# Edge stage: scanning the segment flags in place from the shared table, and keeping the row numbers for the per-edge one-hot in PSUM

A Trainium2 kernel in raw Bass, reviewed for correctness before it was run.

## The reference

~~~python
import numpy as np
import jax
import jax.numpy as jnp
def _softmax(x, axis=-1):
    return jax.nn.softmax(x, axis=axis)
def _gelu(x):
    return jax.nn.gelu(x, approximate=True)
def _silu(x):
    return jax.nn.silu(x)
def _sigmoid(x):
    return jax.nn.sigmoid(x)
def _layernorm(x, axis=-1, eps=1e-05):
    m = jnp.mean(x, axis=axis, keepdims=True)
    v = jnp.var(x, axis=axis, keepdims=True)
    return (x - m) / jnp.sqrt(v + eps)
def _scatter_add(tgt, idx, src, axis=0):
    return tgt.at[idx].add(src)
def _segment_sum(src, seg, n):
    return jax.ops.segment_sum(src, seg, n)
kernel_name = 'mk_gnn_preln_d1_gnn_r8_7d2c9c'
def setup_inputs(seed: int=0):
    np.random.seed(seed)
    _w = jnp.asarray
    def _rec_inputs():
        import jax
        import jax.numpy as jnp
        _gk = jax.random.key(seed)
        x = -0.000202 + 1 * jax.random.normal(jax.random.fold_in(_gk, 1), (6250, 128), jnp.float32)
        src = jax.random.randint(jax.random.fold_in(_gk, 2), (100000,), 0, 6250, jnp.int32)
        dst = jnp.minimum((6250 * jax.random.uniform(jax.random.fold_in(_gk, 3), (100000,)) ** 2.0).astype(jnp.int32), 49999)
        _o = jnp.argsort(dst, stable=True)
        src = src[_o]
        dst = dst[_o]
        edge_type_8 = jax.random.randint(jax.random.fold_in(_gk, 12), (100000,), 0, 8, jnp.int32)
        node_type_8 = jax.random.randint(jax.random.fold_in(_gk, 13), (6250,), 0, 8, jnp.int32)
        return (x, src, dst, edge_type_8, node_type_8)
    x, src, dst, edge_type_8, node_type_8 = _rec_inputs()
    def _L0_gnn_setup():
        import jax, jax.numpy as jnp
        import numpy as np
        N = 6250
        E = 50000
        HID = 128
        H = 8
        HS = HID // H
        TN = 8
        R = 8
        L = 2
        OUT = 128
        EPS = 1e-05
        SQRT_D = float(np.sqrt(HS))
        def typed_linear(x, types, W):
            out = jnp.zeros((x.shape[0], W.shape[-1]), x.dtype)
            for t in range(W.shape[0]):
                out = out + jnp.where((types == t)[:, None], x @ W[t], 0.0)
            return out
        def rel_apply(h, etype, W):
            out = jnp.zeros_like(h)
            for r in range(W.shape[1]):
                out = out + jnp.where((etype == r)[:, None, None], jnp.einsum('ehi,hio->eho', h, W[:, r]), 0.0)
            return out
        def gt_layer(x, src, dst, ntype, etype, Wk, Wq, Wv, Wa, pri, Watt, Wmsg, skip, g, b):
            n = x.shape[0]
            k = typed_linear(x, ntype, Wk).reshape(n, H, HS)
            q = typed_linear(x, ntype, Wq).reshape(n, H, HS)
            v = typed_linear(x, ntype, Wv).reshape(n, H, HS)
            k_j, q_i, v_j = (k[src], q[dst], v[src])
            kw = rel_apply(k_j, etype, Watt)
            a = (kw * q_i).sum(-1) * pri[:, etype].T / SQRT_D
            amax = jax.ops.segment_max(a, dst, num_segments=n)
            ex = jnp.exp(a - amax[dst])
            den = jax.ops.segment_sum(ex, dst, num_segments=n)
            alpha = ex / (den[dst] + 1e-16)
            m = rel_apply(v_j, etype, Wmsg)
            agg = jax.ops.segment_sum(alpha[..., None] * m, dst, num_segments=n)
            out = jax.nn.silu(typed_linear(agg.reshape(n, HID), ntype, Wa))
            al = jax.nn.sigmoid(skip[ntype])[:, None]
            out = out * al + x * (1.0 - al)
            mu = out.mean(-1, keepdims=True)
            var = ((out - mu) ** 2).mean(-1, keepdims=True)
            return (out - mu) / jnp.sqrt(var + EPS) * g + b
        key = jax.random.key(seed)
        ks = jax.random.split(key, 12)
        s = 1.0 / np.sqrt(HID)
        sh = 1.0 / np.sqrt(HS)
        return {'x': jax.random.normal(ks[0], (N, HID), jnp.float32), 'edge_index': jax.random.randint(ks[1], (2, E), 0, N, dtype=jnp.int32), 'ntype': jax.random.randint(ks[2], (N,), 0, TN, dtype=jnp.int32), 'etype': jax.random.randint(ks[3], (E,), 0, R, dtype=jnp.int32), 'Wk': jax.random.normal(ks[4], (L, TN, HID, HID), jnp.float32) * s, 'Wq': jax.random.normal(ks[5], (L, TN, HID, HID), jnp.float32) * s, 'Wv': jax.random.normal(ks[6], (L, TN, HID, HID), jnp.float32) * s, 'Wa': jax.random.normal(ks[7], (L, TN, HID, HID), jnp.float32) * s, 'pri': jnp.ones((L, H, R), jnp.float32), 'Watt': jax.random.normal(ks[8], (L, H, R, HS, HS), jnp.float32) * sh, 'Wmsg': jax.random.normal(ks[9], (L, H, R, HS, HS), jnp.float32) * sh, 'skip': jnp.ones((L, TN), jnp.float32), 'ln_g': jnp.ones((L, HID), jnp.float32), 'ln_b': jnp.zeros((L, HID), jnp.float32), 'Wff': jax.random.normal(ks[10], (HID, OUT), jnp.float32) * s, 'bff': jnp.zeros((OUT,), jnp.float32)}
    _L0_gnn_all = _L0_gnn_setup()
    _L0_gnn_in = {k: v for k, v in _L0_gnn_all.items() if k in ('Wk', 'Wq', 'Wv', 'Wa', 'pri', 'Watt', 'Wmsg', 'skip', 'ln_g', 'ln_b', 'Wff', 'bff')}
    del _L0_gnn_all
    return {'x': x, 'src': src, 'dst': dst, 'edge_type_8': edge_type_8, 'node_type_8': node_type_8, 'L0_gnn_Wk': _L0_gnn_in['Wk'], 'L0_gnn_Wq': _L0_gnn_in['Wq'], 'L0_gnn_Wv': _L0_gnn_in['Wv'], 'L0_gnn_Wa': _L0_gnn_in['Wa'], 'L0_gnn_pri': _L0_gnn_in['pri'], 'L0_gnn_Watt': _L0_gnn_in['Watt'], 'L0_gnn_Wmsg': _L0_gnn_in['Wmsg'], 'L0_gnn_skip': _L0_gnn_in['skip'], 'L0_gnn_ln_g': _L0_gnn_in['ln_g'], 'L0_gnn_ln_b': _L0_gnn_in['ln_b'], 'L0_gnn_Wff': _L0_gnn_in['Wff'], 'L0_gnn_bff': _L0_gnn_in['bff']}
def reference(x, src, dst, edge_type_8, node_type_8, L0_gnn_Wk, L0_gnn_Wq, L0_gnn_Wv, L0_gnn_Wa, L0_gnn_pri, L0_gnn_Watt, L0_gnn_Wmsg, L0_gnn_skip, L0_gnn_ln_g, L0_gnn_ln_b, L0_gnn_Wff, L0_gnn_bff):
    import jax
    import jax.numpy as jnp
    def _L0_gnn_ref(x, edge_index, ntype, etype, Wk, Wq, Wv, Wa, pri, Watt, Wmsg, skip, ln_g, ln_b, Wff, bff):
        import jax, jax.numpy as jnp
        import numpy as np
        N = 6250
        E = 50000
        HID = 128
        H = 8
        HS = HID // H
        TN = 8
        R = 8
        L = 2
        OUT = 128
        EPS = 1e-05
        SQRT_D = float(np.sqrt(HS))
        def typed_linear(x, types, W):
            out = jnp.zeros((x.shape[0], W.shape[-1]), x.dtype)
            for t in range(W.shape[0]):
                out = out + jnp.where((types == t)[:, None], x @ W[t], 0.0)
            return out
        def rel_apply(h, etype, W):
            out = jnp.zeros_like(h)
            for r in range(W.shape[1]):
                out = out + jnp.where((etype == r)[:, None, None], jnp.einsum('ehi,hio->eho', h, W[:, r]), 0.0)
            return out
        def gt_layer(x, src, dst, ntype, etype, Wk, Wq, Wv, Wa, pri, Watt, Wmsg, skip, g, b):
            n = x.shape[0]
            k = typed_linear(x, ntype, Wk).reshape(n, H, HS)
            q = typed_linear(x, ntype, Wq).reshape(n, H, HS)
            v = typed_linear(x, ntype, Wv).reshape(n, H, HS)
            k_j, q_i, v_j = (k[src], q[dst], v[src])
            kw = rel_apply(k_j, etype, Watt)
            a = (kw * q_i).sum(-1) * pri[:, etype].T / SQRT_D
            amax = jax.ops.segment_max(a, dst, num_segments=n)
            ex = jnp.exp(a - amax[dst])
            den = jax.ops.segment_sum(ex, dst, num_segments=n)
            alpha = ex / (den[dst] + 1e-16)
            m = rel_apply(v_j, etype, Wmsg)
            agg = jax.ops.segment_sum(alpha[..., None] * m, dst, num_segments=n)
            out = jax.nn.silu(typed_linear(agg.reshape(n, HID), ntype, Wa))
            al = jax.nn.sigmoid(skip[ntype])[:, None]
            out = out * al + x * (1.0 - al)
            mu = out.mean(-1, keepdims=True)
            var = ((out - mu) ** 2).mean(-1, keepdims=True)
            return (out - mu) / jnp.sqrt(var + EPS) * g + b
        src, dst = (edge_index[0], edge_index[1])
        emb = x
        for l in range(L):
            emb = gt_layer(emb, src, dst, ntype, etype, Wk[l], Wq[l], Wv[l], Wa[l], pri[l], Watt[l], Wmsg[l], skip[l], ln_g[l], ln_b[l])
        return emb @ Wff + bff
    edge_index = jnp.stack([src, dst])
    h = jnp.maximum(_layernorm(x, axis=-1), 0.0)
    x = x + _L0_gnn_ref(h, edge_index, node_type_8, edge_type_8, L0_gnn_Wk, L0_gnn_Wq, L0_gnn_Wv, L0_gnn_Wa, L0_gnn_pri, L0_gnn_Watt, L0_gnn_Wmsg, L0_gnn_skip, L0_gnn_ln_g, L0_gnn_ln_b, L0_gnn_Wff, L0_gnn_bff)
    return x
_drawn_inputs = setup_inputs
def setup_inputs(seed=0):
    import zlib
    import numpy as np
    out = dict(_drawn_inputs(seed))
    spreads = {'L0_gnn_pri': (1.0, 0.2),
     'L0_gnn_skip': (1.0, 0.2),
     'L0_gnn_ln_g': (1.0, 0.2),
     'L0_gnn_ln_b': (0.0, 0.1),
     'L0_gnn_bff': (0.0, 0.1)}
    factors = {}
    for name, (base, spread) in spreads.items():
        noise = np.random.default_rng([zlib.crc32(name.encode()), seed]).standard_normal(out[name].shape)
        drawn = base * np.exp(spread * noise) if base else spread * noise
        out[name] = jnp.asarray(drawn.astype(out[name].dtype))
    for name, factor in factors.items():
        out[name] = (out[name] * factor).astype(out[name].dtype)
    return out
~~~

## The kernel before

This version passed the check below.

Parts that the change does not touch are left out, as marked.

~~~python
import concourse.bass as bass
from concourse import mybir
from contextlib import ExitStack
F32 = mybir.dt.float32
BF16 = mybir.dt.bfloat16
I32 = mybir.dt.int32
ALU = mybir.AluOpType
ACT = mybir.ActivationFunctionType
AX = mybir.AxisListType
P = 128
N = 6250
E = 100000
D = 128
H = 8
HS = D // H
TN = 8
R = 8
L = 2
NT = 50
NP = NT * P
TT = N // P + TN
AWAY = 1e6
G = 14
GH = G * H
B = 56
U = 3
T = B * G
EP = T * P
Q = 112
K7 = T // Q
W = K7 * P
NB = 16
BIG = 1e30
EPS = 1e-5
NOWHERE = 200
# ... lines 36 to 44 left out
def constants(nc, sb, sem, weights):
# ... lines 46 to 63 left out
    with nc.sbuf_tensor("iota_i", [P, P], I32) as iota_i, nc.Block() as block:
        @block.gpsimd
        def _(pool):
            g = nc.gpsimd
            g.memset(c["ones"][:, :], 1.0).then_inc(made, 1)
            g.iota(iota_i[:, :], [[1, P]], base=0, channel_multiplier=0).then_inc(made, 1)
            g.iota(c["number_i"][:, :], [[0, 1]], base=0, channel_multiplier=1).then_inc(made, 1)
# ... lines 71 to 86 left out
        def _(dve):
            dve.wait_ge(made, 9)
            nc.vector.tensor_copy(c["number"][:, :], c["number_i"][:, :]).then_inc(copied, 1)
            nc.vector.tensor_copy(c["row"][:, :], iota_i[:, :]).then_inc(copied, 1)
            nc.vector.tensor_copy(c["type_iota"][:, :], iota_i[:, 0:TN]).then_inc(copied, 1)
            nc.vector.tensor_reduce(c["head_of_row"][:, :],
# ... lines 93 to 101 left out
def edge_lists(nc, c, sem, x, ntype, dst, src, etype, edge_dst, edge_key, unsorted, tab, scratch, weights):
    full = E // W
    rest = E - full * W
    EVEN = 96
    s = Signals(sem, "lists")
    with ExitStack() as st:
        sb = lambda n, sh, d=F32: st.enter_context(nc.sbuf_tensor(n, sh, d))
        pb = lambda n, sh: st.enter_context(nc.psum_tensor(n, sh, F32))
# ... lines 110 to 126 left out
        with nc.Block() as block:
# ... lines 128 to 234 left out
            def _(pe):
# ... lines 236 to 240 left out
                t.matmul(ps_before[:, 0:TN * NT], c["before"][:, :], kinds, start=True, stop=True)
                t.matmul(ps_all[:, 0:TN * NT], c["ones"][:, :], kinds, start=True, stop=True).then_inc(s["pe"], 1)
                pe.wait_ge(s["ready"], 3)
                for i in range(NT):
# ... lines 245 to 270 left out
def edge_sort(nc, c, sem, edge_dst, edge_key, unsorted, slots):
    s = Signals(sem, "sort")
    C1, C2 = 10, 6
    with ExitStack() as st:
        sb = lambda n, sh, d=F32: st.enter_context(nc.sbuf_tensor(f"s_{n}", sh, d))
# ... lines 276 to 281 left out
        ps = st.enter_context(nc.psum_tensor("s_ps", [P, P], F32))
        ps1 = st.enter_context(nc.psum_tensor("s_ps1", [P, 1], F32))
# ... lines 284 to 289 left out
        with nc.Block() as block:
# ... lines 291 to 303 left out
            def _(dve):
# ... lines 305 to 313 left out
                with where_unsorted(dve):
# ... lines 315 to 320 left out
                    with dve.Fori(0, T) as t:
# ... lines 322 to 333 left out
                        then(v.tensor_copy(number[:, bass.ds(t, 1)], rank[:, :]))
                        then(v.tensor_tensor(total[:, :], total[:, :], held[:, :], ALU.add), wait=False)
                    then = chain(4 + T * C1)
                    dve.wait_ge(s["loaded"], 48)
# ... lines 338 to 353 left out
            def _(pe):
                with where_unsorted(pe):
                    with pe.Fori(0, T) as t:
                        pe.wait_ge(s["dv"], t * C1 + 7)
                        nc.tensor.matmul(ps[:, :], c["ones"][:, :], diag[:, :], start=True, stop=True).then_inc(s["pe"], 1)
                    pe.wait_ge(s["dv"], 4 + T * C1 + 1)
                    nc.tensor.matmul(ps1[:, :], c["before"][:, :], run[:, NT - 1:NT], start=True, stop=True).then_inc(s["pe"], 1)
            @block.gpsimd
            def _(pool):
# ... lines 363 to 366 left out
                with where_unsorted(pool):
                    pool.wait_ge(s["slots"], 16)
                    ready()
                    with pool.Fori(0, T) as t:
# ... lines 371 to 374 left out
                        ready()
                        g.indirect_dma_start(out=slots[:, :], out_offset=at(idx), in_=total[:, :], in_offset=None).then_inc(s["put"], 16)
                        pool.wait_ge(s["put"], (t + 1) * 16)
                        ready()
# ... lines 379 to 394 left out
def edge_tables(nc, c, sem, x, edge_dst, edge_key, tab, scratch):
    s = Signals(sem, "tables")
    with ExitStack() as st:
        sb = lambda n, sh, d=F32: st.enter_context(nc.sbuf_tensor(n, sh, d))
# ... lines 399 to 406 left out
        HOTS = 4
        ROUNDS = B // HOTS
        AHEAD = 10
# ... lines 410 to 419 left out
        ps_t = [st.enter_context(nc.psum_tensor(f"e_ps_t{u}", [P, K7 + 1, P], F32)) for u in range(2)]
        ps_h = st.enter_context(nc.psum_tensor("e_ps_h", [P, NT], F32))
        ps_s = st.enter_context(nc.psum_tensor("e_ps_s", [P, 256], F32))
        ps_slot = st.enter_context(nc.psum_tensor("e_ps_slot", [P, 512], F32))
        LOADS = 2
        TL = TT // LOADS
        x_in = [s[f"x_in{n}"] for n in range(LOADS)]
        tiles_of = lambda a: a.rearrange("p (q k) -> p k q", k=K7)
        with nc.Block() as block:
# ... lines 429 to 460 left out
            def _(dve):
# ... lines 462 to 496 left out
                def hots(b, u, i):
                    if i is not None:
                        dve.wait_ge(s["counted"], b - HOTS + 1)
                    v.tensor_tensor(hot_lo[u][:, :, :], row_of[:, :, :],
                                    lo_t[:, bass.ds(b * G, G)].rearrange("p (o g) -> p o g", o=1).to_broadcast([P, P, G]),
                                    ALU.is_equal).then_inc(s["hot"], 1)
                    v.tensor_tensor(hot_hi[u][:, :, :], row_of[:, 0:NT, :],
                                    hi_t[:, bass.ds(b * G, G)].rearrange("p (o g) -> p o g", o=1).to_broadcast([P, NT, G]),
                                    ALU.is_equal).then_inc(s["hot"], 1)
                for u in range(HOTS):
                    hots(u, u, None)
# ... lines 508 to 543 left out
            def _(act):
                act.wait_ge(s["pe"], 3)
                nc.scalar.activation(tiles_of(lo_t[:, :]), ps_t[1][:, 0:K7, 0:Q], ACT.Copy).then_inc(s["lows"], 1)
                act.wait_ge(s["rank_ps"], 1)
                nc.scalar.activation(tiles_of(tab["rank"][:, :]), ps_t[1][:, 0:K7, 0:Q], ACT.Copy).then_inc(s["rank_t"], 1)
            @block.tensor
            def _(pe):
# ... lines 551 to 564 left out
                def count(b, u):
                    pe.wait_ge(s["hot"], b * 2 + 2)
                    for g in range(G):
                        last = t.matmul(ps_h[:, :], hot_lo[u][:, :, g], hot_hi[u][:, :, g], start=False, stop=False)
# ... lines 569 to 574 left out
                t.matmul(ps_s[:, 64:64 + NT], c["before"][:, :], has[:, :], start=True, stop=True)
                t.matmul(ps_s[:, 128:128 + NT], c["ones"][:, :], has[:, :], start=True, stop=True).then_inc(s["pe"], 1)
                pe.wait_ge(s["slots"], 2)
                for i in range(NT):
# ... lines 579 to 595 left out
FLAG_STEPS = (10, 20, 30, 40)
def node_stage(nc, c, s, own, spent, l, tab, scratch, acc, weights, out):
    first, last = l == 0, l == L
    KV, NQ, AG = 3, 3, 8
    ABOUT = 4
    GROUPS = -(-NT // ABOUT)
    HALF_R = R * 2 * HS
# ... lines 603 to 607 left out
    with ExitStack() as st:
        sb = lambda n, sh, d=F32: st.enter_context(nc.sbuf_tensor(f"n{l}_{n}", sh, d))
        pb = lambda n, sh: st.enter_context(nc.psum_tensor(f"n{l}_{n}", sh, F32))
# ... lines 611 to 646 left out
        with nc.Block(no_gpsimd_drain=True) as block:
# ... lines 648 to 665 left out
            def _(dve):
# ... lines 667 to 722 left out
                def statistics(i):
# ... lines 724 to 726 left out
                    if i >= 2:
                        dve.wait_ge(s["mean_var"], i - 1)
                    v.bn_stats(stats[u][:, :], xr[:, i, 0:D] if first else h[:, i, :]).then_inc(s["stats"], 1)
                def moments(i):
                    dve.wait_ge(s["stats"], i + 1)
# ... lines 732 to 744 left out
                def normalise(i):
                    dve.wait_ge(s["rstd"], i // 4 + 1)
                    v.tensor_scalar(h[:, i, :], h[:, i, :], mean_var[:, i, 0:1], rstd[:, i:i + 1],
                                    ALU.subtract, ALU.mult).then_inc(s["norm"], 1)
                def flags(k):
                    part = slice(k * B // 4, (k + 1) * B // 4)
                    of, ranks = tab["seam"][:, part, :], tab["ranks"][:, part, :]
                    v.memset(of[:, :, 0:P + 1:P], 0.0).then_inc(s["flag_ends"], 1)
                    v.tensor_tensor(of[:, :, 1:P], ranks[:, :, 1:P], ranks[:, :, 0:P - 1], ALU.subtract).then_inc(s["flag_steps"], 1)
                    dve.wait_ge(s["flag_steps"], k + 1)
                    v.tensor_scalar(of[:, :, 1:P], of[:, :, 1:P], -BIG, None, ALU.mult).then_inc(s["flag_ends"], 1)
                def rows_out(i, q):
                    if q == 2:
# ... lines 758 to 806 left out
            def _(act):
                a = nc.scalar
                if not first:
                    for k in range(1, GROUPS, 2):
                        n = min(ABOUT, NT - k * ABOUT)
                        act.wait_ge(s["sums_t"], k + 1)
                        a.activation(agg[:, k * ABOUT:k * ABOUT + n, :].rearrange("p g d -> p (g d)"), wide[:, k % 4, 0:n * D], ACT.Copy).then_inc(s["agg_a"], 1)
                    a.activation(gates[:, :], skip[:, :], ACT.Sigmoid).then_inc(s["gates"], 1)
                def sums_turned(i):
                    act.wait_ge(s["ag_ps"], i + 1)
                    if i >= 2:
                        act.wait_ge(s["lin"], i - 1)
                    a.activation(ag_t[i % 2][:, :], ps_ag[:, 0:P], ACT.Copy).then_inc(s["ag_t"], 1)
                def silu(i):
                    act.wait_ge(s["lin"], i + 1)
# ... lines 822 to 828 left out
                def normed(i):
                    act.wait_ge(s["off"], i // 4 + 1)
                    a.activation(h[:, i, :], xr[:, i, 0:D], ACT.Relu, bias=off[:, i:i + 1], scale=rstd[:, i:i + 1]).then_inc(s["norm"], 1)
                def rows_turned(i):
                    act.wait_ge(s["turn"], i + 1)
# ... lines 834 to 837 left out
                    else:
                        ins = a.activation(ht[i % 2][:, :], ps_turn[:, 0:P], ACT.Identity, bias=shift[:, 0:1], scale=gain[:, 0:1])
                    ins.then_inc(s["ht"], 1)
                def rows_out(i, q):
# ... lines 842 to 845 left out
                    a.activation(kv[i % KV][:, :, :, q * 32:(q + 1) * 32].rearrange("p r a f -> p a r f"),
                                 wide[:, q, :].rearrange("p (a r f) -> p a r f", a=2, r=R), ACT.Copy).then_inc(s["kv_a"], 1)
                def projected(i):
                    act.wait_ge(s["qkv"], i + 1)
                    if i >= 2:
                        act.wait_ge(s["rel"], i - 1)
                    a.activation(kv_t[i % 2][:, :, :], pairs(ps_out), ACT.Copy).then_inc(s["kv_t"], 1)
                def queries_out(i):
                    if i >= NQ:
                        act.wait_ge(q_put[i % NQ], count(q_put, i, i // NQ))
                    act.wait_ge(s["qkv"], i + 1)
                    a.activation(q_sb[i % NQ][:, :], ps_out[:, 2 * P:3 * P], ACT.Copy).then_inc(s["q_sb"], 1)
                def step(i):
                    if real(i) and not last:
# ... lines 860 to 866 left out
                    if real(i + 4) and (i + 4) % 4 == 0:
                        root((i + 4) // 4)
                    if real(i + 3) and first:
                        normed(i + 3)
                    if real(i + 9) and not first:
                        silu(i + 9)
                    if real(i + 10) and not first:
                        sums_turned(i + 10)
                over(step)
            @block.tensor
            def _(pe):
                t = nc.tensor
                if not first:
                    for k in range(GROUPS):
                        if k >= 4:
# ... lines 882 to 912 left out
                def relate(i):
                    pe.wait_ge(s["kv_t"], i + 1)
                    if i == 0:
                        pe.wait_ge(s["built"], 1)
                        if not first:
                            pe.wait_ge(s["agg_v"], -(-GROUPS // 2))
                            pe.wait_ge(s["agg_a"], GROUPS // 2)
# ... lines 920 to 933 left out
                def step(i):
                    if real(i) and not last:
                        relate(i)
                    if real(i + 1) and not last:
                        project(i + 1)
                    if real(i + 9) and not first:
                        linear(i + 9)
                    if real(i + 2):
                        turn_rows(i + 2)
                    if real(i + 10) and not first:
                        turn_sums(i + 10)
                    if real(i + 1) and last:
# ... lines 946 to 948 left out
            def _(pool):
# ... lines 950 to 966 left out
                def put_out(i):
                    pool.wait_ge(s["y"], i + 1)
                    g.indirect_dma_start(out=out[:, :], out_offset=at(tab["id"], i), in_=y[i % NQ][:, :], in_offset=None,
                                         bounds_check=N - 1, oob_is_err=False).then_inc(q_put[i % NQ], 16)
                if not first:
                    for i in range(AG - 1):
                        gather(i)
                def step(i):
                    if real(i + 9 + AG) and not first:
                        gather(i + 9 + AG)
                    if real(i):
# ... lines 978 to 989 left out
FOUR = 4
BANKS = 3
EDGE_TILES = -(-E // P)
SIZES = (G,) * (B - 1) + (EDGE_TILES - (B - 1) * G,)
BATCHES = len(SIZES)
FIRST = tuple(sum(SIZES[:b]) for b in range(BATCHES + 1))
FOURS = tuple(tuple(range(g, min(g + FOUR, n)) for g in range(0, n, FOUR)) for n in SIZES)
GROUP = tuple(sum(len(fours) for fours in FOURS[:b]) for b in range(BATCHES + 1))
UNTIL = tuple(FIRST[b] + four[-1] + 1 for b in range(BATCHES) for four in FOURS[b])
def edge_stage(nc, c, s, rows_in, spent, l, tab, scratch, acc, weights):
    q_in = [s[f"q_in{u}"] for u in range(2)]
    ranks_in = [s[f"ranks_in{u}"] for u in range(2)]
    EARLY = 8
    with ExitStack() as st:
        sb = lambda n, sh, d=F32: st.enter_context(nc.sbuf_tensor(f"g{l}_{n}", sh, d))
        pb = lambda n, sh: st.enter_context(nc.psum_tensor(f"g{l}_{n}", sh, F32))
        rows = [sb(f"rows{j}", [P, G, 2 * D]) for j in range(U)]
        qw = [sb(f"qw{u}", [P, G, D]) for u in range(2)]
        rank_row = sb("rank_row", [P, G * P], BF16)
        hot_t = [sb(f"hot_t{u}", [P, G, P]) for u in range(2)]
        hot = [sb(f"hot{u}", [P, G, P]) for u in range(2)]
        score = sb("score", [P, G, H])
        top, shifted, exp_t, total, alpha = (sb(n, [GH, P]) for n in ("top", "shifted", "exp_t", "total", "alpha"))
        ends = sb("ends", [GH, 4, G])
        tops, sums_of = sb("tops", [H, T + 1]), sb("sums_of", [H, T + 1])
        before, joint, coeff, add = (sb(n, [H, G]) for n in ("before", "joint", "coeff", "add"))
        below, grown, part, share = (sb(n, [H, 2, G]) for n in ("below", "grown", "part", "share"))
        whole = sb("whole", [H, G])
        seam = sb("seam", [GH, P + 1], BF16)
        same = sb("same", [GH, P + 1], BF16)
        scale = [sb(f"scale{u}", [P, 2, G]) for u in range(2)]
        gained = [sb(f"gained{u}", [P, FOUR]) for u in range(BANKS)]
        ps_q = [pb(f"ps_q{u}", [P, FOUR, D]) for u in range(BANKS)]
        ps_sum = [pb(f"ps_sum{u}", [P, FOUR, P]) for u in range(BANKS)]
        ps_a, ps_b = pb("ps_a", [P, 512]), pb("ps_b", [P, 512])
        score_t, ends_ps = ps_a[0:GH, 0:P], ps_a[0:H, P:P + 4 * G]
        fwd, upto, number_ps = ps_a[0:GH, 2 * P:3 * P], ps_a[0:GH, 3 * P:4 * P], ps_a[:, 2 * P - 1:2 * P]
        inverse = fwd
        alpha_ps, scale_ps = ps_b[:, 0:GH], ps_b[:, P:P + 2 * G]
        first_top, last_top, first_sum, last_sum = (ends_ps[:, n * G:(n + 1) * G] for n in range(4))
        def over(body, more):
            for b in range(BATCHES + more):
                body(b)
        def in_flight(b):
            return tuple(b - n if 0 <= b - n < BATCHES else None for n in range(3))
        def loaded(b, late):
            return 16 * sum(max(n - EARLY, 0) if late else min(n, EARLY) for n in SIZES[b % U:b + 1:U])
        def windows(engine, regs, b, g):
            if g == 0:
                at, n = FIRST[b] // G * NB, SIZES[b]
                engine.reg_load(regs[0:n], tab["w0"][0:1, at:at + n])
            return engine.snap(regs[g], min_val=0, max_val=N)
        with nc.Block(no_gpsimd_drain=True) as block:
            @block.sync
            def _(sp):
                spent.clear(sp)
                regs = [sp.alloc_register(f"sp_window{l}_{k}") for k in range(G)]
                def ranks(b):
                    of = scratch["rank16"][FIRST[b] * P:FIRST[b + 1] * P].rearrange("(o w) -> o w", o=1)
                    sp.dma_start(rank_row[:, 0:SIZES[b] * P], of.to_broadcast([P, SIZES[b] * P])).then_inc(ranks_in[b % 2], 16)
                def batch(b):
                    if b >= 2:
                        sp.wait_ge(s["spread"], GROUP[b - 1])
                    for g in range(SIZES[b]):
                        w = windows(sp, regs, b, g)
                        sp.dma_start(qw[b % 2][:, g, :], scratch["q"][bass.ds(w, P), :]).then_inc(q_in[b % 2], 16)
# ... lines 1056 to 1063 left out
            def _(pool):
                g_ = nc.gpsimd
                def batch(b):
                    for g in range(SIZES[b]):
                        if g % FOUR == 0 and b >= U:
                            pool.wait_ge(s["sums"], GROUP[b - U] + g // FOUR + 1)
                        at = FIRST[b] + g
                        g_.indirect_dma_start(out=rows[b % U][:, g, :], out_offset=None, in_=scratch["kv"][:, :],
                                              in_offset=bass.IndirectOffsetOnAxis(ap=tab["key"][:, at:at + 1], axis=0)).then_inc(rows_in[2 * (b % U) + (g >= EARLY)], 16)
                over(batch, 0)
            @block.vector
            def _(dve):
                v = nc.vector
                def one_hot(b):
                    n = SIZES[b]
                    dve.wait_ge(ranks_in[b % 2], 16 * (b // 2 + 1))
                    if b >= 2:
                        dve.wait_ge(s["spread"], GROUP[b - 1])
                    v.tensor_tensor(hot_t[b % 2][:, 0:n, :].rearrange("p g e -> p (g e)"), rank_row[:, 0:n * P], number_ps.to_broadcast([P, n * P]),
                                    ALU.is_equal).then_inc(s["hot_t"], 1)
                def one_hot_by_edge(b):
                    at, n = FIRST[b], SIZES[b]
                    if b >= 2:
                        dve.wait_ge(s["sums"], GROUP[b - 1])
                    v.tensor_tensor(hot[b % 2][:, 0:n, :], tab["rank"][:, at:at + n].rearrange("p (g o) -> p g o", o=1).to_broadcast([P, n, P]),
                                    c["row"][:, :].rearrange("p (o r) -> p o r", o=1).to_broadcast([P, n, P]), ALU.is_equal).then_inc(s["hot"], 1)
                def products(b, k):
                    four = FOURS[b][k]
                    if k == 0:
                        dve.wait_ge(rows_in[2 * (b % U)], loaded(b, False))
                    if k * FOUR == EARLY:
                        dve.wait_ge(rows_in[2 * (b % U) + 1], loaded(b, True))
                    half = rows[b % U][:, four[0]:four[-1] + 1, 0:D]
                    dve.wait_ge(s["spread"], GROUP[b] + k + 1)
                    v.tensor_tensor(half, half, ps_q[(GROUP[b] + k) % BANKS][:, 0:len(four), :], ALU.mult).then_inc(s["prod"], 1)
                def scores(b):
                    n = SIZES[b]
                    dve.wait_ge(s["prod"], GROUP[b + 1])
                    v.reduce_sum(score[:, 0:n, :], rows[b % U][:, 0:n, 0:D].rearrange("p g (h d) -> p g h d", h=H),
                                 axis=AX.X).then_inc(s["score"], 1)
                def of_tiles(a, rows_):
                    return c["tile_mask"][0:rows_, :].rearrange("p (o g) -> p o g", o=1).to_broadcast([rows_, 2, G]), \
                        a[0:rows_, 0:P:P - 1].rearrange("p (a o) -> p a o", o=1).to_broadcast([rows_, 2, G])
                def own_maxima(b):
                    m = SIZES[b] * H
                    dve.wait_ge(s["score_t"], b + 1)
                    dve.wait_ge(s["flags"], 2 * b + 2)
                    v.tensor_tensor_scan(fwd[0:m, :], seam[0:m, 0:P], score_t[0:m, :], -BIG, ALU.add, ALU.max).then_inc(s["chain"], 1)
                    dve.wait_ge(s["chain"], b * CHAIN + 1)
                    v.tensor_tensor_scan(top[0:m, ::-1], seam[0:m, 1:P + 1][:, ::-1], fwd[0:m, ::-1], -BIG, ALU.add, ALU.max).then_inc(s["chain"], 1)
                    dve.wait_ge(s["chain"], b * CHAIN + 2)
                    v.tensor_tensor(shifted[0:m, :], score_t[0:m, :], top[0:m, :], ALU.subtract).then_inc(s["shifted"], 1)
                    mask, two = of_tiles(top, m)
                    v.tensor_tensor(ends[0:m, 0:2, :], mask, two, ALU.mult).then_inc(s["ends"], 1)
                def own_shares(b):
                    m = SIZES[b] * H
                    dve.wait_ge(s["exp_t"], b + 1)
                    v.tensor_tensor_scan(upto[0:m, :], same[0:m, 0:P], exp_t[0:m, :], 0.0, ALU.mult, ALU.add).then_inc(s["chain"], 1)
                    dve.wait_ge(s["chain"], b * CHAIN + 3)
                    v.tensor_tensor_scan(total[0:m, ::-1], seam[0:m, 1:P + 1][:, ::-1], upto[0:m, ::-1], -BIG, ALU.add, ALU.max).then_inc(s["chain"], 1)
                    dve.wait_ge(s["chain"], b * CHAIN + 4)
                    mask, two = of_tiles(total, m)
                    v.tensor_tensor(ends[0:m, 2:4, :], mask, two, ALU.mult).then_inc(s["ends"], 1)
                    v.reciprocal(inverse[0:m, :], total[0:m, :]).then_inc(s["chain"], 1)
                    dve.wait_ge(s["chain"], b * CHAIN + 5)
                    v.tensor_tensor(alpha[0:m, :], exp_t[0:m, :], inverse[0:m, :], ALU.mult).then_inc(s["alpha"], 1)
                def joined_tops(b):
                    at, n = FIRST[b], SIZES[b]
                    dve.wait_ge(s["ends_ps"], b + 1)
                    v.tensor_tensor_scan(tops[:, at + 1:at + 1 + n], tab["pass"][:, at:at + n], last_top[:, 0:n],
                                         tops[:, at:at + 1], ALU.add, ALU.max).then_inc(s["chain"], 1)
                    dve.wait_ge(s["chain"], b * CHAIN + 6)
                    v.tensor_tensor(before[:, 0:n], tops[:, at:at + n], tab["new"][:, at:at + n], ALU.add).then_inc(s["chain"], 1)
                    dve.wait_ge(s["chain"], b * CHAIN + 7)
                    v.tensor_tensor(joint[:, 0:n], before[:, 0:n], first_top[:, 0:n], ALU.max).then_inc(s["chain"], 1)
                    dve.wait_ge(s["chain"], b * CHAIN + 8)
                    v.tensor_tensor(below[:, 1, 0:n], first_top[:, 0:n], joint[:, 0:n], ALU.subtract).then_inc(s["below"], 1)
                    v.tensor_tensor(below[:, 0, 0:n], before[:, 0:n], joint[:, 0:n], ALU.subtract).then_inc(s["below"], 1)
                def joined_sums(b):
                    at, n = FIRST[b], SIZES[b]
                    dve.wait_ge(s["grown"], b + 1)
                    v.scalar_tensor_tensor(out=coeff[:, 0:n], in0=tab["pass"][:, at:at + n], scalar=0.0, in1=grown[:, 0, 0:n], op0=ALU.is_equal, op1=ALU.mult).then_inc(s["chain"], 1)
                    v.scalar_tensor_tensor(out=add[:, 0:n], in0=tab["pass"][:, at:at + n], scalar=0.0, in1=grown[:, 1, 0:n], op0=ALU.is_lt, op1=ALU.max).then_inc(s["chain"], 1)
                    v.tensor_tensor(part[:, 1, 0:n], grown[:, 1, 0:n], first_sum[:, 0:n], ALU.mult).then_inc(s["chain"], 1)
                    dve.wait_ge(s["chain"], b * CHAIN + 10)
# ... lines 1149 to 1161 left out
                def gains(b, k):
                    four, q = FOURS[b][k], GROUP[b] + k
                    dve.wait_ge(s["scale_sb"], b + 1)
                    dve.wait_ge(s["sums"], q + 1)
                    if q >= BANKS:
# ... lines 1167 to 1169 left out
                def messages(b):
                    n = SIZES[b]
                    dve.wait_ge(s["alpha_ps"], b + 1)
                    half = rows[b % U][:, 0:n, D:2 * D].rearrange("p g (h d) -> p g h d", h=H)
                    v.tensor_tensor(half, half, alpha_ps[:, 0:n * H].rearrange("p (g h o) -> p g h o", h=H, o=1).to_broadcast([P, n, H, HS]),
                                    ALU.mult).then_inc(s["message"], 1)
                def step(b):
# ... lines 1177 to 1190 left out
                        own_shares(mid)
                    if has(old, 1):
                        gains(old, 1)
                    if mid is not None:
                        joined_tops(mid)
                        messages(mid)
                        joined_sums(mid)
                    if has(new, 2):
                        products(new, 2)
                    if has(new, 3):
                        products(new, 3)
                    if has(old, 2):
                        gains(old, 2)
                    if new is not None:
                        scores(new)
                    if has(old, 3):
                        gains(old, 3)
                v.memset(acc[:, :], 0.0).then_inc(s["zeroed"], 1)
                v.memset(tops[:, 0:1], -BIG).then_inc(s["zeroed"], 1)
                v.memset(sums_of[:, 0:1], 0.0).then_inc(s["zeroed"], 1)
                v.tensor_copy(number_ps, c["number"][:, :]).then_inc(s["zeroed"], 1)
                dve.wait_ge(s["zeroed"], 4)
                one_hot(0)
                over(step, 2)
            @block.scalar
            def _(act):
                a = nc.scalar
                regs = [act.alloc_register(f"act_window{l}_{k}") for k in range(G)]
                def means(b, k):
                    q = GROUP[b] + k
                    for n, g in enumerate(FOURS[b][k]):
                        w, tile = windows(act, regs, b, g), FIRST[b] + g
                        if n == 0:
                            act.wait_ge(s["gained"], q + 1)
                        if tile == 0:
                            act.wait_ge(s["zeroed"], 4)
                        else:
                            act.wait_ge(s["copied"], tile)
                        a.activation(acc[:, bass.ds(w + 1, P - 1)], ps_sum[q % BANKS][:, n, 1:P], ACT.Copy).then_inc(s["copied"], 1)
                        if tile > 0:
                            act.wait_ge(s["joined"], tile)
                        at = acc[:, bass.ds(w, 1)]
                        a.activation(at, at, ACT.Identity, scale=scale[b % 2][:, 0, g:g + 1], bias=gained[q % BANKS][:, n:n + 1]).then_inc(s["joined"], 1)
                def flags(b):
                    m, first = SIZES[b] * H, FIRST[b] % G * H
                    if b >= 1:
                        act.wait_ge(s["alpha"], b)
                    of_batch = tab["seam"][first:first + m, FIRST[b] // G, :]
                    a.activation(seam[0:m, :], of_batch, ACT.Copy).then_inc(s["flags"], 1)
                    a.activation(same[0:m, :], of_batch, ACT.Relu, bias=c["ones"][first:first + m, 0:1]).then_inc(s["flags"], 1)
                def step(b):
                    new, mid, old = in_flight(b)
                    has = lambda batch, k: batch is not None and k < len(FOURS[batch])
                    if mid is not None:
                        act.wait_ge(s["shifted"], mid + 1)
                        a.activation(exp_t[0:SIZES[mid] * H, :], shifted[0:SIZES[mid] * H, :], ACT.Exp).then_inc(s["exp_t"], 1)
                    if has(old, 0):
                        means(old, 0)
                    if has(old, 1):
                        means(old, 1)
                    if mid is not None:
                        act.wait_ge(s["below"], 2 * mid + 2)
                        a.activation(grown[:, :, 0:SIZES[mid]], below[:, :, 0:SIZES[mid]], ACT.Exp).then_inc(s["grown"], 1)
                    if has(old, 2):
                        means(old, 2)
                    if mid is not None:
                        act.wait_ge(s["scale_ps"], mid + 1)
                        a.activation(scale[mid % 2][:, :, 0:SIZES[mid]], scale_ps[:, 0:2 * SIZES[mid]].rearrange("p (a g) -> p a g", a=2), ACT.Copy).then_inc(s["scale_sb"], 1)
                    if has(old, 3):
                        means(old, 3)
                    if new is not None:
                        flags(new)
                over(step, 2)
                act.wait_ge(s["joined"], EDGE_TILES)
            @block.tensor
            def _(pe):
                t = nc.tensor
                def sums(b, k):
                    q = GROUP[b] + k
                    if k == 0:
                        pe.wait_ge(s["message"], b + 1)
                        pe.wait_ge(s["hot"], b + 1)
                    if q >= BANKS:
                        pe.wait_ge(s["joined"], UNTIL[q - BANKS])
                    for n, g in enumerate(FOURS[b][k]):
                        ins = t.matmul(ps_sum[q % BANKS][:, n, :], rows[b % U][:, g, D:2 * D], hot[b % 2][:, g, :], start=True, stop=True)
                    ins.then_inc(s["sums"], 1)
                def spread(b, k):
                    q = GROUP[b] + k
                    if k == 0:
                        pe.wait_ge(q_in[b % 2], 16 * sum(SIZES[b % 2:b + 1:2]))
                        pe.wait_ge(s["hot_t"], b + 1)
                    if q >= BANKS:
# ... lines 1284 to 1287 left out
                def step(b):
# ... lines 1289 to 1292 left out
                    if mid is not None:
                        m = SIZES[mid] * H
                        pe.wait_ge(s["score"], mid + 1)
                        t.transpose(score_t[0:m, :], score[:, 0:SIZES[mid], :].rearrange("p g h -> p (g h)"), c["ident"][:, :]).then_inc(s["score_t"], 1)
                    if has(new, 1):
                        spread(new, 1)
# ... lines 1299 to 1304 left out
                    if mid is not None:
                        pe.wait_ge(s["ends"], 2 * mid + 2)
                        pe.wait_ge(s["alpha"], mid + 1)
                        t.matmul(ends_ps, c["head_of_row"][0:m, :], ends[0:m, :, :].rearrange("p a g -> p (a g)"), start=True, stop=True).then_inc(s["ends_ps"], 1)
                        t.transpose(alpha_ps[:, 0:m], alpha[0:m, :], c["ident"][0:m, 0:m]).then_inc(s["alpha_ps"], 1)
                    if has(new, 3):
                        spread(new, 3)
# ... lines 1312 to 1315 left out
                    if mid is not None:
                        pe.wait_ge(s["share"], mid + 1)
                        t.matmul(scale_ps[:, 0:2 * SIZES[mid]], c["head_of_feature"][:, :], share[:, :, 0:SIZES[mid]], start=True, stop=True).then_inc(s["scale_ps"], 1)
                over(step, 2)
CHAIN = 16
def gnn(nc: bass.Bass, x, src, dst, edge_type_8, node_type_8, Wk, Wq, Wv, Wa, pri, Watt, Wmsg, skip, ln_g, ln_b,
# ... lines 1322 to 1324 left out
    dram = lambda n, sh, d=F32: nc.dram_tensor(n, sh, d, kind="Internal").ap()
# ... lines 1326 to 1329 left out
    with ExitStack() as st:
        sb = lambda n, s, d=F32: st.enter_context(nc.sbuf_tensor(n, s, d))
        sem = lambda n: st.enter_context(nc.semaphore(n))
        c = constants(nc, sb, sem, weights)
        tab = dict(key=sb("edge_key_sb", [P, T + U * G], I32), tile_type=sb("tile_type", [1, TT], I32),
                   seam=sb("seam_flags", [GH, B, P + 1], BF16),
                   w0=sb("window_starts_sb", [1, B * NB], I32), new=sb("tile_new_sb", [H, T], BF16),
                   id=sb("node_id", [P, TT], I32), slot=sb("node_slot", [P, TT], I32), sum_row=sb("node_sum_row", [P, TT], I32), type=sb("node_type", [P, TT, TN], BF16))
# ... lines 1338 to 1342 left out
        tab["x"] = early.enter_context(nc.sbuf_tensor("node_x", [P, TT, D], F32))
        tab["ranks"] = early.enter_context(nc.sbuf_tensor("tile_ranks", [GH, B, P], BF16))
        places = ExitStack()
        tab["row_b"] = places.enter_context(nc.sbuf_tensor("row_b", [P, P], BF16))
        tab["at_place"] = places.enter_context(nc.sbuf_tensor("at_place", [P, NT, P], BF16))
        tab["in_tile"] = places.enter_context(nc.sbuf_tensor("in_tile", [P, NT, TT], BF16))
# ... lines 1349 to 1363 left out
_INS = ["x", "src", "dst", "edge_type_8", "node_type_8"] + ["L0_gnn_" + n for n in (
    "Wk", "Wq", "Wv", "Wa", "pri", "Watt", "Wmsg", "skip", "ln_g", "ln_b", "Wff", "bff")]
def kernel(**inputs):
# ... lines 1367 to 1371 left out
    for name in _INS:
        a = _np.ascontiguousarray(inputs[name])
        arrays[f"in_{name}"] = a
        args.append(nc.dram_tensor(f"in_{name}", a.shape, mybir.dt.from_np(a.dtype), kind="ExternalInput").ap())
    out = nc.dram_tensor("out_nodes", (N, D), F32, kind="ExternalOutput").ap()
# ... lines 1377 to 1380 left out
~~~

## The change

The edge stage used to have ScalarE copy each batch's segment flags out of `tab["seam"]` into a working tile. The three segmented scans now read `tab["seam"][0:m, b, ...]` directly, so ScalarE makes only the multiplicative form `same`, and VectorE waits for it at its first use in `own_shares`. The row numbers compared in `one_hot_by_edge` are copied once per layer into an unused part of the `ps_b` bank, which leaves that large `tensor_tensor` with one SBUF input. A wait on `scale_sb` keeps the new PSUM read apart from the other users of the bank.

~~~diff
--- before.py
+++ after.py
@@ -1014,9 +1014,8 @@
         tops, sums_of = sb("tops", [H, T + 1]), sb("sums_of", [H, T + 1])
         before, joint, coeff, add = (sb(n, [H, G]) for n in ("before", "joint", "coeff", "add"))
         below, grown, part, share = (sb(n, [H, 2, G]) for n in ("below", "grown", "part", "share"))
         whole = sb("whole", [H, G])
-        seam = sb("seam", [GH, P + 1], BF16)
         same = sb("same", [GH, P + 1], BF16)
         scale = [sb(f"scale{u}", [P, 2, G]) for u in range(2)]
         gained = [sb(f"gained{u}", [P, FOUR]) for u in range(BANKS)]
         ps_q = [pb(f"ps_q{u}", [P, FOUR, D]) for u in range(BANKS)]
@@ -1024,9 +1023,9 @@
         ps_a, ps_b = pb("ps_a", [P, 512]), pb("ps_b", [P, 512])
         score_t, ends_ps = ps_a[0:GH, 0:P], ps_a[0:H, P:P + 4 * G]
         fwd, upto, number_ps = ps_a[0:GH, 2 * P:3 * P], ps_a[0:GH, 3 * P:4 * P], ps_a[:, 2 * P - 1:2 * P]
         inverse = fwd
-        alpha_ps, scale_ps = ps_b[:, 0:GH], ps_b[:, P:P + 2 * G]
+        alpha_ps, scale_ps, row_ps = ps_b[:, 0:GH], ps_b[:, P:P + 2 * G], ps_b[:, 2 * P:3 * P]
         first_top, last_top, first_sum, last_sum = (ends_ps[:, n * G:(n + 1) * G] for n in range(4))
         def over(body, more):
             for b in range(BATCHES + more):
                 body(b)
@@ -1082,12 +1081,14 @@
                     v.tensor_tensor(hot_t[b % 2][:, 0:n, :].rearrange("p g e -> p (g e)"), rank_row[:, 0:n * P], number_ps.to_broadcast([P, n * P]),
                                     ALU.is_equal).then_inc(s["hot_t"], 1)
                 def one_hot_by_edge(b):
                     at, n = FIRST[b], SIZES[b]
+                    if b >= 1:
+                        dve.wait_ge(s["scale_sb"], b)
                     if b >= 2:
                         dve.wait_ge(s["sums"], GROUP[b - 1])
                     v.tensor_tensor(hot[b % 2][:, 0:n, :], tab["rank"][:, at:at + n].rearrange("p (g o) -> p g o", o=1).to_broadcast([P, n, P]),
-                                    c["row"][:, :].rearrange("p (o r) -> p o r", o=1).to_broadcast([P, n, P]), ALU.is_equal).then_inc(s["hot"], 1)
+                                    row_ps.rearrange("p (o r) -> p o r", o=1).to_broadcast([P, n, P]), ALU.is_equal).then_inc(s["hot"], 1)
                 def products(b, k):
                     four = FOURS[b][k]
                     if k == 0:
                         dve.wait_ge(rows_in[2 * (b % U)], loaded(b, False))
@@ -1106,22 +1107,22 @@
                         a[0:rows_, 0:P:P - 1].rearrange("p (a o) -> p a o", o=1).to_broadcast([rows_, 2, G])
                 def own_maxima(b):
                     m = SIZES[b] * H
                     dve.wait_ge(s["score_t"], b + 1)
-                    dve.wait_ge(s["flags"], 2 * b + 2)
-                    v.tensor_tensor_scan(fwd[0:m, :], seam[0:m, 0:P], score_t[0:m, :], -BIG, ALU.add, ALU.max).then_inc(s["chain"], 1)
+                    v.tensor_tensor_scan(fwd[0:m, :], tab["seam"][0:m, b, 0:P], score_t[0:m, :], -BIG, ALU.add, ALU.max).then_inc(s["chain"], 1)
                     dve.wait_ge(s["chain"], b * CHAIN + 1)
-                    v.tensor_tensor_scan(top[0:m, ::-1], seam[0:m, 1:P + 1][:, ::-1], fwd[0:m, ::-1], -BIG, ALU.add, ALU.max).then_inc(s["chain"], 1)
+                    v.tensor_tensor_scan(top[0:m, ::-1], tab["seam"][0:m, b, 1:P + 1][:, ::-1], fwd[0:m, ::-1], -BIG, ALU.add, ALU.max).then_inc(s["chain"], 1)
                     dve.wait_ge(s["chain"], b * CHAIN + 2)
                     v.tensor_tensor(shifted[0:m, :], score_t[0:m, :], top[0:m, :], ALU.subtract).then_inc(s["shifted"], 1)
                     mask, two = of_tiles(top, m)
                     v.tensor_tensor(ends[0:m, 0:2, :], mask, two, ALU.mult).then_inc(s["ends"], 1)
                 def own_shares(b):
                     m = SIZES[b] * H
                     dve.wait_ge(s["exp_t"], b + 1)
+                    dve.wait_ge(s["flags"], b + 1)
                     v.tensor_tensor_scan(upto[0:m, :], same[0:m, 0:P], exp_t[0:m, :], 0.0, ALU.mult, ALU.add).then_inc(s["chain"], 1)
                     dve.wait_ge(s["chain"], b * CHAIN + 3)
-                    v.tensor_tensor_scan(total[0:m, ::-1], seam[0:m, 1:P + 1][:, ::-1], upto[0:m, ::-1], -BIG, ALU.add, ALU.max).then_inc(s["chain"], 1)
+                    v.tensor_tensor_scan(total[0:m, ::-1], tab["seam"][0:m, b, 1:P + 1][:, ::-1], upto[0:m, ::-1], -BIG, ALU.add, ALU.max).then_inc(s["chain"], 1)
                     dve.wait_ge(s["chain"], b * CHAIN + 4)
                     mask, two = of_tiles(total, m)
                     v.tensor_tensor(ends[0:m, 2:4, :], mask, two, ALU.mult).then_inc(s["ends"], 1)
                     v.reciprocal(inverse[0:m, :], total[0:m, :]).then_inc(s["chain"], 1)
@@ -1208,9 +1209,10 @@
                 v.memset(acc[:, :], 0.0).then_inc(s["zeroed"], 1)
                 v.memset(tops[:, 0:1], -BIG).then_inc(s["zeroed"], 1)
                 v.memset(sums_of[:, 0:1], 0.0).then_inc(s["zeroed"], 1)
                 v.tensor_copy(number_ps, c["number"][:, :]).then_inc(s["zeroed"], 1)
-                dve.wait_ge(s["zeroed"], 4)
+                v.tensor_copy(row_ps, c["row"][:, :]).then_inc(s["zeroed"], 1)
+                dve.wait_ge(s["zeroed"], 5)
                 one_hot(0)
                 over(step, 2)
             @block.scalar
             def _(act):
@@ -1222,23 +1224,21 @@
                         w, tile = windows(act, regs, b, g), FIRST[b] + g
                         if n == 0:
                             act.wait_ge(s["gained"], q + 1)
                         if tile == 0:
-                            act.wait_ge(s["zeroed"], 4)
+                            act.wait_ge(s["zeroed"], 5)
                         else:
                             act.wait_ge(s["copied"], tile)
                         a.activation(acc[:, bass.ds(w + 1, P - 1)], ps_sum[q % BANKS][:, n, 1:P], ACT.Copy).then_inc(s["copied"], 1)
                         if tile > 0:
                             act.wait_ge(s["joined"], tile)
                         at = acc[:, bass.ds(w, 1)]
                         a.activation(at, at, ACT.Identity, scale=scale[b % 2][:, 0, g:g + 1], bias=gained[q % BANKS][:, n:n + 1]).then_inc(s["joined"], 1)
                 def flags(b):
-                    m, first = SIZES[b] * H, FIRST[b] % G * H
+                    m = SIZES[b] * H
                     if b >= 1:
                         act.wait_ge(s["alpha"], b)
-                    of_batch = tab["seam"][first:first + m, FIRST[b] // G, :]
-                    a.activation(seam[0:m, :], of_batch, ACT.Copy).then_inc(s["flags"], 1)
-                    a.activation(same[0:m, :], of_batch, ACT.Relu, bias=c["ones"][first:first + m, 0:1]).then_inc(s["flags"], 1)
+                    a.activation(same[0:m, :], tab["seam"][0:m, b, :], ACT.Relu, bias=c["ones"][0:m, 0:1]).then_inc(s["flags"], 1)
                 def step(b):
                     new, mid, old = in_flight(b)
                     has = lambda batch, k: batch is not None and k < len(FOURS[batch])
                     if mid is not None:
~~~

## The check

The check is the build for the chip, then a run in the instruction-level simulator with its race detector on. The run must end, and the outputs must be finite and agree with the reference within bounds. The ways it can end:

A. it passes
B. a data race: two accesses to the same memory (SBUF, PSUM or DRAM) that nothing orders, a PSUM bank conflict among them
C. a semaphore race: a wait that different increments can meet, or an increment or clear that is not ordered with a wait and can change what the wait sees
D. deadlock or hang: instructions wait on each other for ever, whether the build finds the cycle, the simulator stops, or the run times out
E. NaN or inf turns up in an output or on the way
F. wrong values: finite, but they differ from the reference by more than the check allows
G. a read of memory that was never written or still holds another tile's data, or an access out of bounds
H. the build refuses the kernel: no space, an operand or instruction that the hardware rules do not allow, or a check of the builder such as low-precision accumulation
I. the chip stops the program with an error

## The review, before the run

**Least trusted place: the `ps_b` bank.** `row_ps` is columns 256–383. `alpha_ps` takes 0–111 and `scale_ps` 128–155, so no bytes overlap. All three cover all 128 partitions, however, so any two engines there at once collide.

The accesses for one batch m, in order, are:
- VectorE reads `row_ps` in `one_hot_by_edge(m)`.
- TensorE writes `alpha_ps`.
- VectorE reads it in `messages(m)`.
- TensorE writes `scale_ps`.
- ScalarE copies `scale_ps` and raises `scale_sb`.

The links between them:
- The transpose into `alpha_ps` waits for `s["alpha"], mid + 1`, raised late in `own_shares(mid)`. The one-hot call is not among the visible lines of VectorE's `step` from `own_shares(mid)` on, so it lies earlier. VectorE completes in order, so the read is over.
- `messages` waits for `alpha_ps`. The `scale_ps` matmul waits for `share`, which needs the later `joined_sums`.
- ScalarE waits for `s["scale_ps"], mid + 1`.
- The next one-hot, batch m+1, waits `dve.wait_ge(s["scale_sb"], b)` with b = m+1, so the copy of batch m is finished.

The chain closes only if the call in the omitted lines is for `mid`. A call for `new` would already have hung: it needs all sums of `old`, and TensorE's visible slots put `sums(old, 3)` after the wait on `alpha` of `mid`. A call for `old` would race with the copy of `scale_ps` of `old`. But the two `hot` buffers, and the choice of `scale_sb >= b`, fit `mid`.

**Deadlock.** In step s, `one_hot_by_edge(s-1)` needs `scale_sb >= s-1`, the scale of batch s-2. That copy is ScalarE's work of step s-1. It depends on VectorE's `joined_sums` and `gains(old, 2)` of step s-1, both earlier in program order. `gains(old, 0)` already waits for the same value. In step 56, batch 55 needs 55, which arrives.

**Persistence of `row_ps`.** Matmuls and transposes with start semantics clear written-bits over the bank, not data (the Trainium skill, "PSUM — Partial Sum Buffer"). `number_ps` already lives this way in `ps_a`. `row_ps` is written whole before use, and `zeroed` is waited for at 5, which matches five increments on both VectorE and ScalarE.

**Flags.** `flags(b)` now increments once per batch, and the wait is `s["flags"], b + 1`. ScalarE issues `flags(mid)` at the end of the previous step, needing only `alpha` of the batch before it, so there is no cycle. Rewriting `same` waits for `alpha >= b`, which follows the `upto` scan of batch b-1.

**Dropped wait in `own_maxima`.** It guarded the deleted `seam` tile and `same`, and `same` now has its own wait in `own_shares`. `shifted` and `ends` stay protected by the waits on `exp_t` and `ends_ps` in the previous batch. The hand-off of `scale_ps` has its own wait.

**Indexing.** FIRST[b] = 14b for all 56 batches, so the old `first` was always 0 and FIRST[b] // G equals b. The last batch has 12 tiles and m = 96. The integer index drops its dimension, as in `wide[:, q, :]`, so the reversed slices stay two-dimensional.

**Writers of `tab["seam"]`.** `flags(k)` in the node stage writes it in an earlier block. ScalarE already read it across that boundary. During the edge stage it is only read.

**Operand rules.** The one-hot has one PSUM input, `row_ps`, and one SBUF input. The scans keep one SBUF and one PSUM input, all starting at partition 0. bf16 starts such as (129b+1)·2 bytes are element-aligned. PSUM still uses 3+3+2 = 8 banks, and SBUF shrinks.

**Numerics.** The ScalarE copy was bf16 to bf16, so the flags are the same numbers. Row numbers 0–127 are exact in fp32.

A 93%, B 3%, C 0.5%, D 1.5%, E 0.3%, F 0.7%, G 0.3%, H 0.5%, I 0.2%

Forecast: A

## The result

The version passed the check. It also gave the right result on a Trainium2 chip.

## An earlier try

An earlier version of this change failed with a data race:

~~~text
PsumBankConflict: PSUM bank conflict (core 0): DVE READ(g0_ps_b) and the earlier Activation READ(g0_ps_b) both use PSUM bank 7, partitions 0-31, and nothing orders them: the earlier instruction is Activation instruction #413 and engine DVE is only synchronized with Activation instructions through #412. Two engines may not access one 2048-byte PSUM bank within the same 32-partition quadrant at the same time, reads included and whether or not their bytes overlap (here partitions 0-127 on Activation and 0-127 on DVE): the bank is one single-ported RAM per partition and the hardware does not arbitrate. On trn2 the NEFF runs to completion and NRT reports TRAINIUM_NC_ERROR_TYPE_PSUM_COLLISION (NRT_EXEC_COMPLETED_WITH_ERR, code 1004), a colliding read can return corrupted data and a colliding Activation or DVE write is mostly dropped; measured for every pairing of a PE write, an Activation read or write and a DVE read or write in one block, clean across quadrants and across banks. Order the two with a semaphore wait, or put them on different banks. (neuron-cc's scheduler fences such pairs, in a pass concourse does not run; Tile serializes the accesses to each PSUM bank.)
[cut]
~~~

From that version to this one:

~~~diff
--- before.py
+++ after.py
@@ -1076,18 +1076,20 @@
                 def one_hot(b):
                     n = SIZES[b]
                     dve.wait_ge(ranks_in[b % 2], 16 * (b // 2 + 1))
                     if b >= 2:
                         dve.wait_ge(s["spread"], GROUP[b - 1])
                     v.tensor_tensor(hot_t[b % 2][:, 0:n, :].rearrange("p g e -> p (g e)"), rank_row[:, 0:n * P], number_ps.to_broadcast([P, n * P]),
                                     ALU.is_equal).then_inc(s["hot_t"], 1)
                 def one_hot_by_edge(b):
                     at, n = FIRST[b], SIZES[b]
+                    if b >= 1:
+                        dve.wait_ge(s["scale_sb"], b)
                     if b >= 2:
                         dve.wait_ge(s["sums"], GROUP[b - 1])
                     v.tensor_tensor(hot[b % 2][:, 0:n, :], tab["rank"][:, at:at + n].rearrange("p (g o) -> p g o", o=1).to_broadcast([P, n, P]),
                                     row_ps.rearrange("p (o r) -> p o r", o=1).to_broadcast([P, n, P]), ALU.is_equal).then_inc(s["hot"], 1)
                 def products(b, k):
                     four = FOURS[b][k]
                     if k == 0:
                         dve.wait_ge(rows_in[2 * (b % U)], loaded(b, False))
                     if k * FOUR == EARLY:
~~~

## Which parts matter

Each of these was run through the same check:

- the change without its part at lines 1212 to 1212 (from `dve.wait_ge(s["zeroed"], 4)`) of the kernel before: read memory that it had not written, or went out of bounds ("RuntimeError: Attempt to read data for psum tensor g0_ps_b (id: 25) accessed memory that's potentially conflicting with /   - n0_ps_out (line 610, ")

## Why

**The bank after `row_ps` moved in.** `ps_b` now holds `alpha_ps` in columns 0–111, `scale_ps` in 128–155 and `row_ps` in 256–383. The ranges are disjoint, but a bank conflict does not depend on bytes. The new VectorE read in `one_hot_by_edge` meets three other accesses: TensorE's write of `alpha_ps`, TensorE's write of `scale_ps`, and ScalarE's copy of `scale_ps`.

The line that orders the read after earlier traffic is `dve.wait_ge(s["scale_sb"], b)`. For batch b it waits until ScalarE has copied the scale of batch b-1. That copy waits for `s["scale_ps"], mid + 1`, so the same wait also covers TensorE's write before it. On the other side, the next transpose into `alpha_ps` waits for `s["alpha"], mid + 1`, which VectorE raises after the one-hot.

The earlier try decides this. It differed only by lacking that wait, and it failed with "DVE READ(g0_ps_b) and the earlier Activation READ(g0_ps_b)". Both accesses are reads. The message names the bank and not the kernel lines. ScalarE's only read of `ps_b` in the printed code is the `scale_ps` copy, and the one added wait sits in `one_hot_by_edge`, so the pair is well identified.

**Which batch the call takes.** The call is in lines left out, but the lines from `own_shares(mid)` on do not contain it, so it comes earlier in VectorE's step.
- A call for `new` would wait for the scale of `mid`. VectorE would stand at that wait before `joined_sums(mid)` of the same step, and ScalarE's copy depends on `joined_sums` through `share` and `scale_ps`. That would hang.
- A call for `old` would wait only for the batch before `old` and leave the copy of `old` unordered.
- The pass therefore fits `mid`.

**Filling `row_ps`.** `v.tensor_copy(row_ps, c["row"][:, :])` is the only write of those columns in the printed code. With this copy and VectorE's count of 5 left out together, the check stopped on a read of `g0_ps_b` "potentially conflicting with" `n0_ps_out`, so the space had belonged to a tensor of the node stage. One fill per layer suffices because the matmuls and transposes into the bank write other columns, and none of them changes the data of `row_ps`.

**Counts.** Three memsets and two copies make five increments of `zeroed`, and both waits say 5. `flags` fell from two increments per batch to one, and the wait became `s["flags"], b + 1`. Had it stayed `2 * b + 2`, VectorE would wait in `own_shares(0)` for a second increment. That increment comes from `flags(1)`, which ScalarE reaches only after waiting for `below` of batch 0, and VectorE raises `below` after `own_shares(0)`. That would hang; not run.

**Reading the flag table in place.** FIRST[b] is 14b, so the old `first` was 0 and the plane index was b. The scans that read the flags start at partition 0 and use the same bf16 flags as before. `flags(b)` rewrites `same` only after `alpha >= b`, which follows the last scan of `same` in batch b-1.

**Not settled.** No run left out the two `zeroed` counts or the `flags` count separately. Nothing shown says whether the change is faster.

## On a chip

The version gave the right result on a Trainium2 chip, by the result above, so for the run made there correctness is not left to the simulator. Neither the simulator pass nor that result says what moving the row numbers to PSUM does to run time; nothing shown measures it.

## The review in hindsight

The forecast was right. The step that decided it was treating `ps_b` as one shared resource although no bytes overlap, then following the one-hot read to the copy of `scale_ps` and closing the gap with `dve.wait_ge(s["scale_sb"], b)`. The earlier try failed at just that pair once the wait was absent.

One step was weaker than it looked. To exclude a call for `new`, the review said that "TensorE's visible slots put `sums(old, 3)` after the wait on `alpha` of `mid`". The calls of `sums` inside TensorE's `step` are not printed; two of the `spread` calls, and the transposes and matmuls with their waits around the gaps, are. The printed code held a firmer argument. The new wait itself would need the scale of `mid`, which depends on `joined_sums(mid)`, later in the same VectorE step.

The review did not name what would happen if `row_ps` were never filled. It did check that the tile "is written whole before use", and the run with that part left out confirms that this mattered.

## What to carry to other kernels

When a constant operand moves from SBUF into spare columns of a PSUM bank, list every engine that touches that bank and order the new read, and the write that fills the region, against each of them, reads included. The Trainium skill, "PSUM — Partial Sum Buffer", gives bank and 32-partition quadrant as the unit of collision, and the earlier try failed on two reads of different columns. Check also that the new region is filled before its first read, since it may have belonged to an earlier tensor.
